# A change to a kernel

A Trainium2 kernel in raw Bass. Each change is traced through the code before it is run; then its result is given, and at the end why.

## The inputs

From the reference program:

~~~python
kernel_name = 'mk_gnn_ffn_d2_gnn_r32_2df3e9'
~~~

The reference program's inputs, by name, type and shape:

~~~text
x: float32 [3125, 256]
src: int32 [53125]
dst: int32 [53125]
edge_weight1: float32 [53125, 1]
L0_gnn_Wq: float32 [256, 256]
L0_gnn_Wk: float32 [256, 256]
L0_gnn_Wv: float32 [256, 256]
L0_gnn_Wp: float32 [256, 256]
L0_gnn_bp: float32 [256]
L0_gnn_ln1_g: float32 [256]
L0_gnn_ln1_b: float32 [256]
L0_gnn_ln2_g: float32 [256]
L0_gnn_ln2_b: float32 [256]
L0_gnn_W1: float32 [256, 1024]
L0_gnn_b1: float32 [1024]
L0_gnn_W2: float32 [1024, 256]
L0_gnn_b2: float32 [256]
L0_ffn_router_w: float32 [8, 256]
L0_ffn_w1: float32 [8, 256, 256]
L0_ffn_b1: float32 [8, 256]
L0_ffn_w2: float32 [8, 256, 256]
L0_ffn_b2: float32 [8, 256]
L1_gnn_W0: float32 [256, 256]
L1_gnn_b0: float32 [256]
L1_gnn_g0: float32 [256]
L1_gnn_beta0: float32 [256]
L1_gnn_W1: float32 [256, 256]
L1_gnn_b1: float32 [256]
L1_gnn_g1: float32 [256]
L1_gnn_beta1: float32 [256]
L1_ffn_Wr: float32 [256, 8]
L1_ffn_br: float32 [8]
L1_ffn_ln_g: float32 [8, 256]
L1_ffn_ln_b: float32 [8, 256]
L1_ffn_W1: float32 [8, 256, 1024]
L1_ffn_b1: float32 [8, 1024]
L1_ffn_W2: float32 [8, 1024, 256]
L1_ffn_b2: float32 [8, 256]
~~~

## The kernel

This version passes the check below. Parts that the changes do not touch are left out, as marked.

~~~python
import math
import numpy as np
import concourse.bass as bass
from concourse import mybir
from contextlib import ExitStack
F32 = mybir.dt.float32
F16 = mybir.dt.float16
F32R = mybir.dt.float32r
I32 = mybir.dt.int32
U16 = mybir.dt.uint16
ALU = mybir.AluOpType
ACT = mybir.ActivationFunctionType
# ... lines 13 to 22 left out
GT = 2
GTURN = 8
# ... lines 25 to 39 left out
GK = -(-(NT * -(-ET // GT) + 2 * GTURN) // P)
# ... lines 41 to 44 left out
KVW = QW + D
# ... lines 46 to 81 left out
F_KBASE = F_GRPW + GK * NT
F_END = F_KBASE + NW
def constants():
    c = np.zeros((P, C_END), np.float32)
    p = np.arange(P)
    c[:, C_IDENT:C_IDENT + P] = np.eye(P)
    c[:, C_IOTA:C_IOTA + P] = p
    c[:, C_TRI:C_TRI + P] = p[:, None] < p[None, :]
    c[:, C_ONES:C_ONES + P] = 1
    c[:, C_WBASE:C_WBASE + NT + 1] = P * np.arange(NT + 1)
    row = p[:, None] + P * np.arange(NT)
    c[:, C_VALID:C_VALID + NT] = row < N
    trash = np.where(row[:, :, None] < N, 0, NSLOT + row[:, :, None] - (NT - 1) * P + P * np.arange(TOPK))
    c[:, C_TRASH:C_TRASH + NT * TOPK] = trash.reshape(P, -1)
    c[:, C_RANK:C_RANK + NT * NEXP] = np.tile(NEXP - np.arange(NEXP), NT)
    c[:, C_WCOL] = p
    c[:, C_COUNT:C_COUNT + NO + 1] = np.arange(NO + 1)
    c[:, C_GROUP:C_GROUP + NGRP] = GN * np.arange(NGRP) + GN - 1
    c[:, C_NEAR:C_NEAR + NGRP] = P - (GN * np.arange(NGRP) + GN - 1)
    c[:, C_UNIT:C_UNIT + UNITS] = UNIT_LO[:UNITS]
    return c
def edge_constants():
    c = np.zeros((P, F_END), np.float32)
    c[:, F_TILE1:F_TILE1 + ETP] = np.arange(ETP) + 1
    c[:, F_TILER:F_TILER + ETP] = ETP - np.arange(ETP)
    c[:, F_GRP:F_GRP + GK] = np.arange(P)[:, None] * GK + np.arange(GK)
    c[:, F_GRPW:F_GRPW + GK * NT] = np.tile(np.arange(NT), GK)
    c[:, F_KBASE:F_KBASE + NW] = P * np.arange(NW)
    return c
class Chain:
    def __init__(self, eng, sem):
        self.eng, self.sem, self.n = eng, sem, 0
    def __call__(self, ins):
        ins.then_inc(self.sem, 1)
        self.n += 1
        self.eng.wait_ge(self.sem, self.n)
def over_tiles(eng, step, count=NT):
    step(0, 0, 0, True, False)
    step(1, 1, 0, True, False)
    with eng.Fori(1, (count - 1) // 2) as i:
        step(2 * i, 0, i, False, False)
        step(2 * i + 1, 1, i, False, False)
    step(count - 1, 0, (count - 1) // 2, False, True)
def over_tiles_by_four(eng, step):
    for b in range(4):
        step(b, b, 0, True, False)
    with eng.Fori(1, NT // 4) as i:
        for b in range(4):
            step(4 * i + b, b, i, False, False)
    step(NT - 1, 0, NT // 4, False, True)
def over_pairs(eng, pairs, step):
    step(0, 0, 0, True, False)
    step(1, 1, 0, True, False)
    with eng.Fori(1, pairs) as i:
        step(2 * i, 0, i, False, False)
        step(2 * i + 1, 1, i, False, False)
def over_odd(eng, pairs, step):
    step(0, 0, 0, True, False)
    step(1, 1, 0, True, False)
    step(2, 0, 1, False, False)
    with eng.Fori(1, pairs) as i:
        step(2 * i + 1, 1, i, False, False)
        step(2 * i + 2, 0, i + 1, False, False)
def wait_if(eng, sem, value):
    if not isinstance(value, int) or value > 0:
        eng.wait_ge(sem, value)
def recycle_semaphores(nc):
    nums = sorted(set(nc.released_uncleared_semaphores))
    runs = []
    for n in nums:
        if runs and runs[-1][1] == n:
            runs[-1][1] = n + 1
        else:
            runs.append([n, n + 1])
    with nc.Block() as block:
        @block.gpsimd
        def _(pool):
            for lo, hi in runs:
                pool.sem_clear(range(lo, hi))
def own_or_first(n):
    return n if n >= TOGETHER else n - n % GN
def back_of(n, turn):
    return 16 * TOPK * turn * (1 if n >= TOGETHER else GN)
SOFTWARE = (["amax_kv_in"] + [f"kv_in{r}" for r in range(GTURN)] +
            [f"scattered{layer}_{g}" for layer, count in ((0, NGRP), (1, UNITS)) for g in range(count)] +
            [f"y_in{n}" for n in range(NT) if n == own_or_first(n)])
def at(i, n=1):
    return bass.ds(i, n)
def column(ap, n):
    return ap[:, at(n)]
def finish_ln(k, tag):
    nc, ST = k["nc"], k["ST"]
    with ExitStack() as s:
        tmp = s.enter_context(nc.sbuf_tensor("ln_tmp" + tag, [P, 5, NT + 1], F32))
        msum, diff, m2, sq, std = (tmp[:, j, :] for j in range(5))
        var = k["VAR"][:]
        step = s.enter_context(nc.semaphore("ln_step" + tag))
        var_ready = s.enter_context(nc.semaphore("ln_var_ready" + tag))
        std_ready = s.enter_context(nc.semaphore("ln_std_ready" + tag))
        block = s.enter_context(nc.Block())
        @block.vector
        def _(dve):
            link = Chain(dve, step)
            dve.tensor_tensor(msum, ST[:, :, 1], ST[:, :, 4], ALU.add).then_inc(step, 1)
            dve.tensor_tensor(diff, ST[:, :, 1], ST[:, :, 4], ALU.subtract).then_inc(step, 1)
            link.n = 2
            link(dve.tensor_tensor(m2, ST[:, :, 2], ST[:, :, 5], ALU.add))
            link(dve.tensor_tensor(sq, diff, diff, ALU.mult))
            link(dve.tensor_scalar(m2, m2, 1.0 / D, None, ALU.mult))
            dve.scalar_tensor_tensor(out=var, in0=sq, scalar=0.25, in1=m2, op0=ALU.mult,
                                     op1=ALU.add).then_inc(var_ready, 1)
            dve.wait_ge(std_ready, 1)
            link(dve.reciprocal(k["RSTD"][:], std))
            link(dve.scalar_tensor_tensor(out=k["NMR"][:], in0=msum, scalar=-0.5, in1=k["RSTD"][:],
                                          op0=ALU.mult, op1=ALU.mult))
        @block.scalar
        def _(act):
            act.wait_ge(var_ready, 1)
            act.activation(std, var, ACT.Sqrt, bias=k["EPSC"][:, 0:1]).then_inc(std_ready, 1)
def front(k):
    nc, a, C, ST, X, QX = k["nc"], k["a"], k["C"], k["ST"], k["X"], k["QX"]
    TC = ETP // TCH
    PARTS = ((0, 6), (6, 15), (15, NT))
    HR = 4
    ident, ones = C[:, C_IDENT:C_IDENT + P], C[:, C_ONES:C_ONES + P]
    with ExitStack() as s:
        def sb(name, shape, dt=F32):
            return s.enter_context(nc.sbuf_tensor(name, shape, dt))
        def sem(name):
            return s.enter_context(nc.semaphore(name))
        dsti = sb("dst_int", [P, ETP], I32)
        nfirst, nspan, ncnt = sb("nar_first", [NW, 1]), sb("nar_span", [NW, 1], I32), sb("nar_cnt", [NW, 1])
        nspanf = sb("nar_span_f", [NW, 1])
        nrows = sb("nar_rhs", [NW, 2, NW])
        ntab, ninc, nzero = sb("nar_table", [1, 2, NW]), sb("nar_inc", [1, 2, NW // 2]), sb("nar_zero", [1, NW])
        nfrom, nto = sb("nar_from", [NW, 1]), sb("nar_to", [NW, 1])
        wlo, whi = sb("win_lo", [TC, TCH]), sb("win_hi", [TC, TCH])
        dlo, dhi = sb("diag_lo", [TC, TCH, TC]), sb("diag_hi", [TC, TCH, TC])
        ge, both = sb("win_ge", [NW, ETP]), sb("win_both", [NW, ETP])
        last1, firstr = sb("last_plus1", [NW, 1]), sb("first_rev", [NW, 1])
        span, cnt = sb("win_span", [NT, 1]), sb("win_cnt", [NT, 1])
        spani, cnti = sb("win_span_i", [NT, 1], I32), sb("win_cnt_i", [NT, 1], I32)
        both2 = sb("win_rhs", [NT, 2, NT])
        ws = sb("win_start_cnt", [P, 2, NT])
        zero = sb("win_zero", [P, NT])
        cinc, base = sb("win_cinc", [P, NT]), sb("win_base", [P, NT])
        big = sb("grp_big", [P, GK, NT])
        wv, tv = sb("grp_w", [P, GK]), sb("grp_t", [P, GK])
        table = sb("grp_table", [P, GK], I32)
        pairf, pairi = sb("pair_f", [1, 1]), sb("pair_i", [1, 1], I32)
        w = sb("qkv_w", [P, KD, 3 * D])
        ln = sb("ln_tmp0", [P, 5, NT + 1])
        hs = [sb(f"h_row{b}", [P, D]) for b in range(HR)]
        hT = [sb(f"hT{b}", [P, KD, P]) for b in range(2)]
        kv = [sb(f"kv_out{b}", [P, KVW]) for b in range(HR)]
        sq = [sb(f"qk_square{b}", [P, 2 * D]) for b in range(HR)]
        norm = sb("qk_norm", [P, NT, 2 * HEADS])
        srcf, quarter, dlow = sb("src_f", [P, ETP]), sb("src_quarter", [P, ETP]), sb("dst_window", [P, ETP])
        count, countf, nought, smod, key = k["COUNT"], k["COUNTF"], k["NOUGHT"], k["SMOD"], k["KEY"]
        pD = s.enter_context(nc.psum_tensor("p_dst", [P, 4 * P], F32))
        pLo = s.enter_context(nc.psum_tensor("p_lo", [NW, 4 * P], F32))
        pHi = s.enter_context(nc.psum_tensor("p_hi", [NW, 4 * P], F32))
        pT = s.enter_context(nc.psum_tensor("p_hT", [P, 4, P], F32))
        pQ = [s.enter_context(nc.psum_tensor(f"p_q{b}", [P, 2 * D], F32)) for b in range(2)]
        pKV = [s.enter_context(nc.psum_tensor(f"p_kv{b}", [P, 2 * D], F32)) for b in range(2)]
        pN, pW = pD[:, 0:2 * NW], pD[:, 2 * NW:2 * NW + 2 * NT]
        edge_const_in = sem("edge_const_in")
# ... lines 249 to 313 left out
        def _(dve):
# ... lines 315 to 407 left out
            link(dve.scalar_tensor_tensor(out=span[:], in0=last1[0:NT, :], scalar=float(GT - 1 - ETP),
                                          in1=firstr[0:NT, :], op0=ALU.add, op1=ALU.add))
            link(dve.tensor_scalar(spani[:], span[:], 0.0, None, ALU.max))
            link(dve.tensor_scalar(cnti[:], spani[:], GT.bit_length() - 1, None, ALU.arith_shift_right))
# ... lines 412 to 433 left out
            link(dve.scalar_tensor_tensor(out=base[:], in0=base[:], scalar=-float(GT), in1=ws[:, 0, :],
# ... lines 435 to 451 left out
            link(dve.scalar_tensor_tensor(out=tv[:], in0=grp, scalar=float(GT), in1=tv[:],
# ... lines 453 to 458 left out
            link(dve.tensor_scalar(pairi[:], cinc[0:1, NT - 1:NT], float(GTURN - 1), None, ALU.add))
            link(dve.tensor_scalar(k["GTURNS"][:], pairi[:], GTURN.bit_length() - 1, None, ALU.arith_shift_right))
# ... lines 461 to 586 left out
def adjacency(k):
# ... lines 588 to 590 left out
    with ExitStack() as s:
        def sb(name, shape, dt=F32):
            return s.enter_context(nc.sbuf_tensor("adj_" + name, shape, dt))
        def sem(name):
            return s.enter_context(nc.semaphore("adj_" + name))
# ... lines 596 to 635 left out
        def _(dve):
# ... lines 637 to 664 left out
            link(dve.tensor_scalar(runs[:, 0:1], k["GTURNS"][:], float(GTURN), -1.0, ALU.mult, ALU.add))
            link(dve.memset(runs[:, 1:2], float(GT - 1)))
# ... lines 667 to 675 left out
        def _(pe):
            def window(w, b, i):
                p = b % 2
                _, m, v0 = chunks_of(pe, ENG.PE, w)
                def add_nothing(first):
                    for c in range(2):
                        mm = pe.matmul(pA[p][:, c, 4 * P - 1:4 * P], nought[:], count[:, 0:1], start=first, stop=not first)
                    return mm
                pe.wait_ge(evicted, w + 1)
                add_nothing(True)
                with pe.Fori(0, m) as j:
                    for n in range(CHUNK):
                        if n == CHUNK - 1:
                            pe.wait_ge(last_made[p], v0 + j + 1)
                        elif n < 2 or n == 3:
                            pe.wait_ge(made[p], (v0 + j) * (CHUNK // 2) + (n + 1) // 2 + 1)
                        for c in range(2):
                            mm = pe.matmul(pA[p][:, c, 0:QS // 2], ohk[p][:, n, :],
                                           ohs[p][:, n, c * (QS // 2):(c + 1) * (QS // 2)], start=False, stop=False)
                    mm.then_inc(used[p], 1)
                add_nothing(False).then_inc(summed, 1)
            over_windows(pe, window)
        @block.scalar
        def _(act):
            act.sem_inc(evicted, 2)
            for b in range(TURN):
                act.sem_inc(stored[b], 16)
            def last_onehot(w, b):
                p = b % 2
                f, m, v0 = chunks_of(act, ENG.Activation, w)
                with act.Fori(0, m) as j:
                    t = nc.s_assert_within(f + CHUNK * j + CHUNK - 1, 0, ETP + CHUNK - 1,
                                           skip_runtime_bounds_check_because=WITHIN)
                    act.wait_ge(used[p], v0 + j + 1)
                    act.activation(far[p][:], countf[:], ACT.Square, scale=-1.0,
                                   bias=column(smod, t)).then_inc(far_ready[p], 1)
                    act.wait_ge(far_ready[p], v0 + j + 1)
                    act.activation(ohs[p][:, CHUNK - 1, :], far[p][:], ACT.Relu, bias=C[:, C_ONES:C_ONES + 1],
                                   scale=-1.0).then_inc(last_made[p], 1)
            def evict(w, b, turn):
                act.wait_ge(stored[b], 16 * turn + 16)
                act.wait_ge(summed, w + 1)
                act.copy(out[b][:].rearrange("p (c s) -> p c s", c=2), pA[b % 2][:, :, 0:QS // 2]).then_inc(evicted, 1)
            act.wait_ge(all_ready, 1)
            act.activation(bound[:, 0:2], mostall[:, 0:2], ACT.Sqrt).then_inc(root_ready, 1)
            last_onehot(0, 0)
            with act.Fori(0, NW // TURN - 1) as i:
                for b in range(TURN):
                    last_onehot(TURN * i + b + 1, (b + 1) % TURN)
                    evict(TURN * i + b, b, i)
            for w in range(NW - TURN, NW):
                if w + 1 < NW:
                    last_onehot(w + 1, (w + 1) % TURN)
                evict(w, w % TURN, w // TURN)
def normalise(eng, k, out, rows, n):
    return eng.tensor_scalar(out, rows, column(k["RSTD"], n), column(k["NMR"], n), ALU.mult, ALU.add)
def heads(ap):
    return ap.rearrange("p (h c) -> p h c", c=HD + 1)
def group_of(nc, engine, table, u):
    packed, = table_values(nc, engine, table, u, [GPACK * (NT + 1) - 1])
    why = "the chip computed the table within these bounds"
    return (nc.s_assert_within(packed & (GPACK - 1), 0, ET, skip_runtime_bounds_check_because=why),
            nc.s_assert_within(packed >> (GPACK.bit_length() - 1), 0, NT, skip_runtime_bounds_check_because=why))
def attention_edges(k):
    nc, a, C, QX, ACC = k["nc"], k["a"], k["C"], k["QX"], k["ACC"]
    ident, where = C[:, C_IDENT:C_IDENT + P], k["WHERE"]
    ENG = mybir.EngineType
    RING = GTURN
    SOON = RING - 1
    with ExitStack() as s:
        def sb(name, shape, dt=F32):
            return s.enter_context(nc.sbuf_tensor(name, shape, dt))
        def sem(name):
            return s.enter_context(nc.semaphore(name))
        kv = [sb(f"kv_pair{r}", [P, GT, KVW]) for r in range(RING)]
        idx = [sb(f"gather_idx{r}", [P, GT], I32) for r in range(RING)]
        spare = k["R"][:].rearrange("p n d -> p (n d)")
        oh = [spare[:, GT * P * r:GT * P * (r + 1)].rearrange("p (j q) -> p j q", q=P) for r in range(RING)]
        dist = [sb(f"dst_distance{q}", [P, GT, P]) for q in range(2)]
        oht = [sb(f"onehot_turned{q}", [P, GT, P]) for q in range(2)]
        prod = sb("qk_prod", [P, GT, QW])
        red = [sb(f"qk_sum{q}", [P, GT, HEADS]) for q in range(2)]
        wv = [spare[:, GT * (P * RING + VWC * v):GT * (P * RING + VWC * (v + 1))].rearrange("p (j c) -> p j c", c=VWC)
              for v in range(4)]
        pQ = [s.enter_context(nc.psum_tensor(f"p_edge_q{q}", [P, GT, 4 * P], F32)) for q in range(2)]
        pT = [s.enter_context(nc.psum_tensor(f"p_turned{q}", [P, 4, P], F32)) for q in range(2)]
        pA = [s.enter_context(nc.psum_tensor(f"p_sums{q}", [P, 4 * P], F32)) for q in range(2)]
        kv_in, idx_ready = [k[f"kv_in{r}"] for r in range(RING)], sem("idx_ready")
        tally = sem("tally")
        oh_ready, turned, oht_ready, q_ready = sem("oh_ready"), sem("oh_turned"), sem("oht_ready"), sem("q_ready")
        prod_ready, red_ready, exp_ready, wv_ready = (sem("prod_ready"), sem("red_ready"), sem("exp_ready"),
                                                      sem("wv_ready"))
        sums_ready, acc_done, dist_ready = sem("pair_sums_ready"), sem("acc_done"), sem("dist_ready")
        block = s.enter_context(nc.Block())
        def over_pairs_of_tiles(eng, step):
            turns = eng.value_load(k["GTURNS"][0:1, 0:1], min_val=2, max_val=NG // GTURN - 1)
            for r in range(RING):
                step(r, r, 0, True)
            with eng.Fori(1, turns) as i:
                for r in range(RING):
                    step(RING * i + r, r, i, False)
            return turns
        @block.gpsimd
        def _(pool):
# ... lines 780 to 785 stand in the diff
            over_pairs_of_tiles(pool, step)
        @block.vector
        def _(dve):
            def weigh(u, r):
                dve.wait_ge(exp_ready, u + 1)
                dve.tensor_tensor(wv[r % 4][:, :, 0:D].rearrange("p j (h c) -> p j h c", c=HD),
                                  kv[r][:, :, QW:KVW].rearrange("p j (h c) -> p j h c", c=HD),
                                  wv[r % 4][:, :, D:VW].unsqueeze(3).to_broadcast([P, GT, HEADS, HD]),
                                  ALU.mult).then_inc(wv_ready, 1)
            def fetch(u, r):
                t, _ = group_of(nc, ENG.DVE, k["GROUPS"], u)
                dve.tensor_copy(idx[r][:], k["SRC"][:, at(t, GT)]).then_inc(idx_ready, 1)
            def accumulate(u, q, sums, before):
                _, w = group_of(nc, ENG.DVE, k["GROUPS"], u)
                dve.wait_ge(sums_ready, sums)
                dve.wait_ge(acc_done, before)
                dve.tensor_tensor(ACC[:, at(w), :], ACC[:, at(w), :], pA[q][:, 0:VWC].unsqueeze(1),
                                  ALU.add).then_inc(acc_done, 1)
            def step(u, r, i, first):
                q = r % 2
                dve.wait_ge(kv_in[r], 16 * GT * (i + 1))
                dve.wait_ge(q_ready, u + 1)
                wait_if(dve, red_ready, u)
                dve.tensor_tensor(prod[:], kv[r][:, :, 0:QW], pQ[q][:, :, 0:QW], ALU.mult).then_inc(prod_ready, 1)
                if not (first and r == 0):
                    weigh(u - 1, (r - 1) % RING)
                fetch(u + SOON, (r + SOON) % RING)
                dve.wait_ge(prod_ready, u + 1)
                wait_if(dve, exp_ready, u - 1)
                dve.tensor_reduce(red[q][:].rearrange("p j h -> p (j h)"),
                                  prod[:].rearrange("p j (h c) -> p (j h) c", c=HD + 1), AX.X,
                                  ALU.add).then_inc(red_ready, 1)
                if not (first and r < 3):
                    accumulate(u - 3, 1 - q, u, u + 1)
            for v in range(4):
                dve.memset(wv[v][:, :, VW:VWC], 1.0)
            dve.sem_inc(acc_done, 4)
            for u in range(SOON):
                fetch(u, u)
            n = over_pairs_of_tiles(dve, step)
            weigh(RING * n - 1, RING - 1)
            accumulate(RING * n - 3, 1, RING * n, RING * n + 1)
            accumulate(RING * n - 2, 0, RING * n + 1, RING * n + 2)
            accumulate(RING * n - 1, 1, RING * n + 2, RING * n + 3)
        @block.scalar
        def _(act):
            def onehots(u, r, q):
                t, w = group_of(nc, ENG.Activation, k["GROUPS"], u)
                wait_if(act, oh_ready, u - 1)
                for j in range(GT):
                    ins = act.activation(dist[q][:, j, :], where[:, at(w), :].squeeze(1), ACT.Square, scale=-1.0,
                                         bias=column(k["DST"], t + j))
                ins.then_inc(dist_ready, 1)
                act.wait_ge(dist_ready, u + 1)
                wait_if(act, sums_ready, u - 5)
                act.activation(oh[r][:], dist[q][:], ACT.Relu, bias=C[:, C_ONES:C_ONES + 1],
                               scale=-1.0).then_inc(oh_ready, 1)
            def copy_turned(u, q):
                act.wait_ge(turned, u + 1)
                wait_if(act, q_ready, u - 1)
                act.copy(oht[q][:], pT[q][:, 0:GT, :]).then_inc(oht_ready, 1)
            def step(u, r, i, first):
                q = r % 2
                t, _ = group_of(nc, ENG.Activation, k["GROUPS"], u)
                copy_turned(u + 2, q)
                act.wait_ge(red_ready, u + 1)
                wait_if(act, sums_ready, u - 1)
                for j in range(GT):
                    ins = act.activation(wv[r % 4][:, j, D:VW], red[q][:, j, :], ACT.Exp, scale=1.0 / math.sqrt(HD),
                                         bias=column(k["BIAS"], t + j))
                ins.then_inc(exp_ready, 1)
                onehots(u + 4, (r + 4) % RING, q)
            act.activation(red[0][:, 0, 0:1], k["EPSC"][:], ACT.Exp)
            onehots(0, 0, 0)
            onehots(1, 1, 1)
            copy_turned(0, 0)
            copy_turned(1, 1)
            onehots(2, 2, 0)
            onehots(3, 3, 1)
            over_pairs_of_tiles(act, step)
        @block.tensor
        def _(pe):
            def turn(u, r, q):
                pe.wait_ge(oh_ready, u + 1)
                wait_if(pe, oht_ready, u - 1)
                for j in range(GT):
                    mm = pe.transpose(pT[q][:, j, :], oh[r][:, j, :], ident)
                mm.then_inc(turned, 1)
            def spread_q(u, q):
                _, w = group_of(nc, ENG.PE, k["GROUPS"], u)
                pe.wait_ge(oht_ready, u + 1)
                wait_if(pe, prod_ready, u - 1)
                for j in range(GT):
                    mm = pe.matmul(pQ[q][:, j, 0:QW], oht[q][:, j, :], QX[:, at(w), :].squeeze(1), start=True,
                                   stop=True)
                mm.then_inc(q_ready, 1)
            def sum_up(u, r, q, weighed):
                pe.wait_ge(wv_ready, weighed)
                pe.wait_ge(acc_done, u + 3)
                for j in range(GT):
                    mm = pe.matmul(pA[q][:, 0:VWC], oh[r][:, j, :], wv[r % 4][:, j, :], start=(j == 0), stop=(j == GT - 1))
                mm.then_inc(sums_ready, 1)
            def step(u, r, i, first):
                q = r % 2
                spread_q(u + 2, q)
                turn(u + 3, (r + 3) % RING, 1 - q)
                if not (first and r < 2):
# ... lines 893 to 902 left out
def attention_max(k):
# ... lines 904 to 906 left out
    with ExitStack() as s:
        def sb(name, shape, dt=F32):
            return s.enter_context(nc.sbuf_tensor("amax_" + name, shape, dt))
        def sem(name):
            return s.enter_context(nc.semaphore("amax_" + name))
        idx, kv = sb("idx", [P, 1], I32), sb("kv", [P, KVW])
# ... lines 913 to 919 left out
        idx_ready, tally, kv_in = sem("idx_ready"), sem("tally"), k["amax_kv_in"]
# ... lines 921 to 924 left out
        def over_edge_tiles(eng, step_of):
            groups = eng.value_load(k["MAXRUNS"][0:1, 0:1], min_val=1, max_val=NG)
            tiles = eng.value_load(k["MAXRUNS"][0:1, 1:2], min_val=1, max_val=GT)
            with eng.Fori(0, groups) as g:
                with eng.Fori(0, tiles) as j:
                    step_of(GT * g + j, g, j)
        @block.gpsimd
        def _(pool):
            def tile(v, g, j):
# ... lines 934 to 936 left out
                pool.tensor_copy(idx[:], k["SRC"][:, at(t + j)]).then_inc(idx_ready, 1)
                pool.wait_ge(idx_ready, v + 1)
                pool.sem_inc(tally, 1)
                pool.indirect_dma_start(kv[:], None, a["kv"], bass.IndirectOffsetOnAxis(
                    ap=idx[:, 0:1], axis=0)).then_inc(kv_in, 16)
            over_edge_tiles(pool, tile)
        @block.vector
        def _(dve):
            STEPS = 7
            def tile(v, g, j):
# ... lines 947 to 956 left out
                dve.wait_ge(kv_in, 16 * v + 16)
# ... lines 958 to 991 left out
def attention_out(k):
    nc, a, C, X, ACC, R, ST = k["nc"], k["a"], k["C"], k["X"], k["ACC"], k["R"], k["ST"]
    ident = C[:, C_IDENT:C_IDENT + P]
    with ExitStack() as s:
        def sb(name, shape, dt=F32):
            return s.enter_context(nc.sbuf_tensor(name, shape, dt))
        def sem(name):
            return s.enter_context(nc.semaphore(name))
# ... lines 1000 to 1015 left out
        def _(dve):
# ... lines 1017 to 1025 left out
            def step(n, b, i, first, last):
# ... lines 1027 to 1032 left out
                if not first or b:
# ... lines 1034 to 1049 left out
        def _(act):
            def step(n, b, i, first, last):
# ... lines 1052 to 1056 left out
        def _(pe):
# ... lines 1058 to 1063 left out
            def step(n, b, i, first, last):
# ... lines 1065 to 1074 left out
def ffn_blocks(k, ln2):
# ... lines 1076 to 1087 left out
    with ExitStack() as s:
        def sb(what, shape, dt=F32):
            return s.enter_context(nc.sbuf_tensor("ffn" + what, shape, dt))
        def sem(what):
            return s.enter_context(nc.semaphore("ffn" + what))
# ... lines 1093 to 1123 left out
        def _(dve):
# ... lines 1125 to 1140 left out
            def step(j, b, i, first, last):
# ... lines 1142 to 1208 left out
        def _(act):
            def step(j, b, i, first, last):
                if not first:
# ... lines 1212 to 1231 left out
        def _(pe):
# ... lines 1233 to 1239 left out
            def step(j, b, i, first, last):
# ... lines 1241 to 1266 left out
        def sem(name):
            return stack.enter_context(nc.semaphore(tag + name))
# ... lines 1269 to 1410 left out
def moe_route(k, layer):
# ... lines 1412 to 1415 left out
    with ExitStack() as s:
        def sb(name, shape, dt=F32):
            return s.enter_context(nc.sbuf_tensor(tag + name, shape, dt))
        def sem(name):
            return s.enter_context(nc.semaphore(tag + name))
# ... lines 1421 to 1423 left out
        m1, m2, rank, wsum = (sb(n, [P, NT]) for n in ("first", "second", "rank", "wsum"))
        member, cum, slot = sb("member", bytok), k["RUN"], sb("slot", byexp)
        before = sb("before", bytok)
# ... lines 1427 to 1533 left out
class Order:
    def __init__(self, k, stack, tag, p_keys, p_rows):
# ... lines 1536 to 1545 left out
        self.first, self.by = sb("first_tile", [1, NB]), sb("needed_by", [1, NGRP, NB])
# ... lines 1547 to 1550 left out
    def vector(self, dve):
# ... lines 1552 to 1592 left out
        link(dve.tensor_copy(self.first[:], self.p_rows[0:1, NB:2 * NB]))
        link(dve.tensor_copy(k["WHEN"][:], self.p_rows[0:1, 2 * NB:3 * NB]))
        link(dve.tensor_tensor(self.by[:], self.first[:].unsqueeze(1).to_broadcast(shape),
# ... lines 1596 to 1630 left out
def experts(k, layer):
# ... lines 1632 to 1640 left out
    RING = 8
    with ExitStack() as s:
        def sb(what, shape, dt=F32):
            return s.enter_context(nc.sbuf_tensor(tag + what, shape, dt))
        def sem(what):
            return s.enter_context(nc.semaphore(tag + what))
# ... lines 1647 to 1685 left out
        def _(sp):
# ... lines 1687 to 1702 left out
            def light_step(j, b, i, first, last):
                load_rows(j + 1, 1 - b, j)
                _, e = block_of(nc, mybir.EngineType.SP, k, j)
                if not first:
# ... lines 1707 to 1709 left out
            def step(j, b, i, first, last):
                e = load_rows(j, b, j - 1)
                if first:
                    load_rest(e, b)
                if not first:
                    sp.wait_ge(y_done, j - 1)
                    sp.sem_inc(tally, 1)
                if layer and (not first or j == 1):
                    sp.dma_start(pack[b][:, 0:G], a[name][at(e), :, 0:G].squeeze(0)).then_inc(pack_in[b], 16)
                if not first:
# ... lines 1720 to 1754 left out
        def _(pool):
            for n in range(NT):
                pool.wait_ge(normed_ready, n + 1)
                for j in range(TOPK):
                    pool.indirect_dma_start(a["slots_in"], bass.IndirectOffsetOnAxis(ap=k["SLOT"][:, n, j:j + 1], axis=0),
# ... lines 1760 to 1768 left out
            for g in range(NGRP):
# ... lines 1770 to 1774 left out
                for n in range(GN * g, min(GN * g + GN, NT)):
                    for j in range(TOPK):
                        pool.indirect_dma_start(back[:, n, j, :], None, a["slots_out"], bass.IndirectOffsetOnAxis(
                            ap=k["CSLOT"][:, n, j:j + 1], axis=0)).then_inc(back_in[n], 16)
# ... lines 1779 to 1781 left out
        def _(dve):
# ... lines 1783 to 1793 left out
            def step(j, b, i, first, last):
# ... lines 1795 to 1798 left out
                wait_if(dve, y_out[b], 16 * i if not first else 0)
# ... lines 1800 to 1849 left out
        def _(act):
# ... lines 1851 to 1853 left out
            def step(j, b, i, first, last):
                if layer:
                    if not first:
# ... lines 1857 to 1879 left out
        def _(pe):
# ... lines 1881 to 1887 left out
            def step(j, b, i, first, last):
# ... lines 1889 to 1930 left out
def graph_and_experts(k):
# ... lines 1932 to 1945 left out
    RING, SUMS = 4, 8
# ... lines 1947 to 1953 left out
    with ExitStack() as s:
        def sb(name, shape, dt=F32):
            return s.enter_context(nc.sbuf_tensor("ge_" + name, shape, dt))
        def sem(name):
            return s.enter_context(nc.semaphore("ge_" + name))
# ... lines 1959 to 2004 left out
        member, cum, before = ([carve(NEXP, COUNT[ph]) for ph in range(2)] for _ in range(3))
# ... lines 2006 to 2014 left out
        limit, end, begin, last, first, key, past, full, early, pos, shift, word, unit = (carve(1) for _ in range(13))
        unit_of, diag, less, hit = carve(UNITS), carve(P), carve(NB), carve(NO)
        fresh = carve(NO)
        nearest, by, need = carve(NO), carve(NGRP, NO), carve(NGRP)
# ... lines 2019 to 2261 left out
        def _(pool):
# ... lines 2263 to 2270 left out
            for ph in range(2):
                pool.wait_ge(slots_ready, 2 * ph + 1)
                units = [u for u in range(UNITS) if SPAN[ph][0] <= UNIT_LO[u] < SPAN[ph][1]]
                for u in units:
                    for n in range(UNIT_LO[u], UNIT_LO[u + 1]):
                        pool.wait_ge(normed_ready, n + 1)
                        for j in range(TOPK):
                            pool.indirect_dma_start(a["slots_in"], bass.IndirectOffsetOnAxis(
                                ap=k["SLOT"][:, n, j:j + 1], axis=0), normed[:, n, :], None).then_inc(scattered[u], 16)
# ... lines 2280 to 2286 left out
            for g in range(NGRP):
# ... lines 2288 to 2292 left out
                for n in range(GN * g, min(GN * g + GN, NT)):
                    for j in range(TOPK):
                        pool.indirect_dma_start(back[j][:, n, :], None, a["slots_out"], bass.IndirectOffsetOnAxis(
                            ap=k["CSLOT"][:, n, j:j + 1], axis=0)).then_inc(back_in[n], 16)
# ... lines 2297 to 2299 left out
        def _(dve):
# ... lines 2301 to 2536 left out
            def late_keys():
# ... lines 2538 to 2557 left out
                tile_of(begin[:, 0:1], first, ohA, cell, ALU.is_le)
                link(dve.tensor_scalar(past, binc[1][:, NEXP - 1:NEXP], pid, None, ALU.is_le))
                link(dve.tensor_scalar(word, early, -1.0, 1.0, ALU.mult, ALU.add))
                link(dve.tensor_tensor(word, word, first, ALU.mult))
# ... lines 2562 to 2569 left out
                link(dve.tensor_scalar(first, first, -1.0, float(P), ALU.mult, ALU.add))
                link(dve.tensor_scalar(past, past, -1.0, 1.0, ALU.mult, ALU.add))
                link(dve.tensor_tensor(first, first, past, ALU.mult))
# ... lines 2573 to 2751 left out
        def _(pe):
# ... lines 2753 to 2836 left out
            def sort_rows(ph):
                n = NO if ph else AHEAD
                third = first[:, 0:1] if ph else ones[:, 0:1]
# ... lines 2840 to 2952 left out
def expert_packs(w1, b1, g, b, w2, b2):
    out = []
    for e in range(len(w1)):
        out.append(np.concatenate([chunks(w1[e]).reshape(P, -1), chunks(w2[e]).reshape(P, -1), cols(b1[e]),
                                   cols(g[e]), cols(b[e]), spread(b2[e])], axis=1))
    return np.stack(out)
def layout(inputs):
# ... lines 2960 to 2965 left out
    return {
# ... lines 2967 to 2970 left out
        "w_qkv": chunks(np.concatenate([i["L0_gnn_Wq"], i["L0_gnn_Wk"], i["L0_gnn_Wv"]], axis=1)),
# ... lines 2972 to 2983 left out
def program(nc, a):
    with ExitStack() as life:
# ... lines 2986 to 2988 left out
        for name in SOFTWARE:
# ... lines 2990 to 3045 left out
~~~

## The check

Each version is built for the chip and then run in the instruction-level simulator with its race detector on. The run must end, and the outputs must be finite and agree with the reference within bounds. A version can fail by a data race, a semaphore race, a deadlock, NaN or inf, wrong values, a read of memory that it has not written, or a refusal by the build. The simulator fills memory that was never written with NaN and refuses most reads of bytes that still belong to an earlier tile. The race detector takes semaphore waits and drains, with what follows from them, as order. Queue order serves between TensorE's matmuls and transposes, except in the row-tile case below; on another engine it does not order a compute instruction's write after an earlier compute instruction's read, whatever the distance. It also counts as data races, when nothing orders them, two engines on one PSUM bank and 32-partition quadrant, reads included; two matmuls from different row tiles of one tiling mode into one bank and quadrant; and two Pool instructions in which different Q7 cores both read or both write the same 16 partitions, the cores being counted from each operand's start partition. A wait on an engine's compute instruction covers its earlier compute instructions. Most reads of SBUF or PSUM bytes last written under another tensor's name are refused, padding included.

## Change 1, to the kernel above

~~~diff
--- before.py
+++ after.py
@@ -780,6 +780,10 @@
             def step(u, r, i, first):
                 pool.wait_ge(idx_ready, u + 1)
                 pool.sem_inc(tally, 1)
+                if r > 0:
+                    pool.wait_ge(kv_in[r - 1], 16 * GT * i + 16)
+                elif not first:
+                    pool.wait_ge(kv_in[RING - 1], 16 * GT * i - 16)
                 for j in range(GT):
                     pool.indirect_dma_start(kv[r][:, j, :], None, a["kv"], bass.IndirectOffsetOnAxis(
                         ap=idx[r][:, j:j + 1], axis=0)).then_inc(kv_in[r], 16)
~~~

### Trace

1. The diff has one hunk, in `step(u, r, i, first)` of `attention_edges` on the Pool queue. Two alternative waits stand between `pool.sem_inc(tally, 1)` and the gathers. For `r > 0` the wait is on `kv_in[r - 1]` at `16 * GT * i + 16`; for `r == 0` past the first trip it is on `kv_in[RING - 1]` at `16 * GT * i - 16`. No buffer, shape, PSUM bank or increment changes.

2. Constants: `GT = 2`, `GTURN = 8`, `RING = GTURN`, so there are eight semaphores `kv_in[0..7]`. Each `step` issues `for j in range(GT)` two gathers, each with `.then_inc(kv_in[r], 16)`. After trip i, semaphore r rests at 32(i + 1). The existing reader agrees: `dve.wait_ge(kv_in[r], 16 * GT * (i + 1))` asks for 32, 64, and so on.

3. First trip, i = 0. At r = 0 neither branch applies, because `first` is true. At r = 1 Pool waits for `kv_in[0] >= 16`, and at r = 7 for `kv_in[6] >= 16`. Middle trip, i = 3: at r = 0 the wait is `kv_in[7] >= 80`, where trip 2 takes that semaphore from 64 to 96; at r = 4 it is `kv_in[3] >= 112`, where trip 3 takes it from 96 to 128. Last trip, i = n - 1: the targets are 32n - 16, and at r = 0 the wait is at 32n - 48 on `kv_in[7]`, whose range in trip n - 2 is 32n - 64 to 32n - 32. Every target is the midpoint of the pair's range.

4. Can a target be unreachable and deadlock? The gathers of step u - 1 are issued earlier on the same Pool queue and need nothing from step u. Their completions push the semaphore past the midpoint. Pool then proceeds, so DVE receives `kv_in[r]` as before and goes on to `fetch`. No wait cycle arises.

5. Can older trips still be adding to the same semaphore? Pool step u - 1 needs `idx_ready` at u, which comes from `fetch` in DVE step u - 8. DVE step u - 9, earlier on that queue, waited for `kv_in[r - 1]` at its full previous total. So before the pair of step u - 1 is issued, the semaphore stands settled at 32i, and exactly two gathers, j = 0 and j = 1, can be adding.

6. Which of those two meets 32i + 16? They are issued back to back with no wait between them: the new wait precedes the `for j` loop and concerns the neighbour slot. The DMA page of the Trainium skill says a DMA's 16 is posted as +1 by each of up to 16 engines that finish independently, and that two DMAs in flight on one semaphore let the later one's early increments fill the count of the earlier. It also says nothing orders DMAs across the engines. So 32i + 16 may be reached by j = 0 alone, by j = 1 alone, or by a mixture with neither landed.

7. Is there an order that makes j = 0 certain to be first? Both come from the Pool queue, and issue order there is not completion order. `tally` is incremented before the pair and says nothing about completion. `idx_ready` covers DVE's index copy and its earlier compute instructions, but neither gather of the pair. No printed line closes it: this is a wait that different increments can meet.

8. Does the wait harm data? Nothing in `step` reads `kv[r - 1]` on Pool; the consumer is DVE, behind the full 32(i + 1). The writes into `kv[r]` stay behind `idx_ready` as before. Values therefore stay correct on any schedule, and no new data access appears.

9. Legality: `kv_in` is indexed by Python integers 0 to 7, and the targets are expressions in the loop value of the same kind as DVE's. For `r == 0` in the loop i starts at 1, giving 16, so no negative target occurs. The names `RING` and `kv_in` are defined in the enclosing function before `step`.

10. Weighing: space, deadlock, values and data order are closed. The open fault is the half-count wait, met already at u = 1 with `kv_in[0] >= 16` while two unordered gathers each add 16. It is present in every step after the first. The forecast is a semaphore race reported at the Pool wait.

Verdict before the run: it fails with a semaphore race (chance of passing: 9 in 100).

### Result

The version failed with a semaphore race.

~~~text
SemaphoreRace: Pool (I-2552) waits for semaphore $101 kv_in0 >= 16, which can be met by Pool (I-2544) (incremented it to 16) and also by Pool (I-2547) (incremented it to 32): on hardware the wait may pass after either.
~~~

## Trying a fix

Steps 6 and 7 found this fault: the message's Pool wait I-2552 is the one at r = 1, i = 0 for kv_in0 >= 16, and I-2544 and I-2547 are the gathers j = 0 and j = 1 of step 0. Only the full 32 names both.

~~~diff
--- before.py
+++ after.py
@@ -780,9 +780,9 @@
             def step(u, r, i, first):
                 pool.wait_ge(idx_ready, u + 1)
+                if r > 0:
+                    pool.wait_ge(kv_in[r - 1], 16 * GT * (i + 1))
+                elif not first:
+                    pool.wait_ge(kv_in[RING - 1], 16 * GT * i)
                 pool.sem_inc(tally, 1)
-                if r > 0:
-                    pool.wait_ge(kv_in[r - 1], 16 * GT * i + 16)
-                elif not first:
-                    pool.wait_ge(kv_in[RING - 1], 16 * GT * i - 16)
                 for j in range(GT):
                     pool.indirect_dma_start(kv[r][:, j, :], None, a["kv"], bass.IndirectOffsetOnAxis(
~~~

The targets become 32(i + 1) and, at r = 0, 32i on kv_in[7]: both gathers of the preceding step are counted, and the next pair on that semaphore is issued after the wait. Those gathers need nothing from the waiting step, so no cycle arises. The waits now precede the tally increment, as the printed loop-valued waits before gathers do. The remaining risk is a left-out line or a fault that the first message hid; it weighs little. Chance of passing: 94 in 100.

The patched version passed the check.

The run confirms that the full counts, with the waits moved ahead of `tally`, pass the check; the patched version was not run on a chip. It does not show that the move was needed, as no run tested it alone. The patch cures the fault but adds more order than the change asked for: Pool now waits for both gathers of the preceding step, so neither can still be in flight when the next pair is issued, as the half count allowed.

## Why change 1 failed

A wait on a semaphore must be met by one set of increments only. The message states the rule, and the DMA page of the Trainium skill supports it: engines finish independently, and two DMAs in flight on one semaphore can fill each other's count. Among DMA increments, as here, one left out of the count is safe only when it is ordered after the wait or after the counted ones, and the other gather of the pair is neither. Before the change, the printed wait on `kv_in` in this block was DVE's, for the full count.

On a chip the wait could pass before the j = 0 gather has landed, but the printed code reads `kv[r]` only on DVE, behind the full `16 * GT * (i + 1)`. So no data depends on the half count, and only the checker objects. Not run on a chip.

The trace in hindsight. Steps 6 and 7 decided it, and they hold. Step 3's targets recount correctly: 16 at i = 0, 80 and 112 around i = 3, 32n - 48 at r = 0 of the last trip. Step 5 rightly narrows the candidates to two, since DVE's full wait for the previous use precedes the `fetch` that lets the slot be refilled. Step 10 placed the report at u = 1, as printed. Steps 4 and 8, no deadlock and correct values, were not tested in the failing version, whose run stopped at the race; the patched version ended with values within bounds, but under a wait for the full pair.

To carry over. When a wait is added on a semaphore that several DMAs in flight increment, check that each increment its value leaves out is ordered after the wait or after the counted increments. If one is not, wait for the total that includes it, put a wait between the DMAs, or give the awaited DMA its own semaphore.
